# A change to a kernel

A Trainium2 kernel in raw Bass. Each change is traced through the code before it is run; then its result is given, and at the end why.

## The inputs

The reference program's inputs, by name, type and shape:

~~~text
L0_attn_x: float32 [4, 1024, 512]
L0_attn_norm1_w: float32 [512]
L0_attn_wq: float32 [512, 256]
L0_attn_wk: float32 [512, 256]
L0_attn_wv: float32 [512, 512]
L0_attn_w_ig: float32 [512, 8]
L0_attn_b_ig: float32 [8]
L0_attn_w_fg: float32 [512, 8]
L0_attn_b_fg: float32 [8]
L0_attn_w_og: float32 [512, 512]
L0_attn_mh_w: float32 [512]
L0_attn_w_out: float32 [512, 512]
L0_attn_norm2_w: float32 [512]
L0_attn_w_gate: float32 [512, 2048]
L0_attn_w_up: float32 [512, 2048]
L0_attn_w_down: float32 [2048, 512]
L0_ffn_lut: float32 [16]
L0_ffn_gate_idx: int32 [1376, 512]
L0_ffn_up_idx: int32 [1376, 512]
L0_ffn_down_idx: int32 [512, 1376]
~~~

## The kernel

This version passes the check below. Parts that the changes do not touch are left out, as marked.

~~~python
import concourse.bass as bass
from concourse import mybir
from contextlib import ExitStack
import numpy as np
P = 128
D = 512
KT = D // P
H = 8
DQ = 32
DV = 64
VS = DV + 1
G = 2
HG = H // G
BATCH, SEQ = 4, 1024
TOK = 512
NB = TOK // P
HALVES = SEQ // TOK
# ... lines 18 to 24 left out
UNITS = NB * G
# ... lines 26 to 78 left out
class Steps:
    def __init__(self, sem, per_pass, names, credit=0, ahead=0):
        self.sem, self.per_pass, self.names, self.credit, self.ahead = sem, per_pass, names, credit, ahead
    def of(self, at, k, name):
        n = len(self.names)
        step = self.names.index(name) + 1
        b, half = at
        const = (half * self.per_pass) * n + step + self.credit + self.ahead * n
        if isinstance(k, int):
            const, k = const + k * n, None
        value = b * (HALVES * self.per_pass * n) + const
        return value if k is None else value + k * n
    def before(self, at):
        return self.of(at, 0, self.names[0]) - 1
class FirstAhead(Steps):
    def __init__(self, sem, per_pass, names, early, credit=0):
        Steps.__init__(self, sem, per_pass, names, credit)
# ... lines 96 to 103 left out
class Tiles:
    def __init__(self, sems, per_pass, done):
        self.gate = Steps(sems["pe_gate"], per_pass, ["done"], credit=done)
        self.up = Steps(sems["pe_up"], per_pass, ["done"], credit=2 + done)
        self.down = Steps(sems["pe_down"], per_pass, ["done"], credit=2 + done)
        self.tanh = Steps(sems["act_tanh"], per_pass, ["done"], credit=done)
        self.hid = Steps(sems["act_hid"], per_pass, ["hi"], credit=done)
        self.gated = Steps(sems["vec_gate"], per_pass, ["done"], credit=1 + done)
        self.hm = Steps(sems["vec_hm"], per_pass, ["done"], credit=1 + done)
        self.low = Steps(sems["pool_hid"], per_pass, ["lo"], credit=1 + done)
def program(nc, x, w_attn, w_gates, norm1, b_gates, mh_w, norm2, w_mlp, lut, idx, out):
# ... lines 115 to 117 left out
    with ctx:
        def sb(name, shape, dt=f32):
            return ctx.enter_context(nc.sbuf_tensor(name, shape, dt))
        def sem(name):
            return ctx.enter_context(nc.semaphore(name))
        mlp_parts = nc.dram_tensor("mlp_parts", (NM, P, 6 * D), f32, kind="Internal").ap()
# ... lines 124 to 129 stand in the diff
        with nc.sbuf_tensor("look_w", [P, 16, D], f32) as look_w:
            pass
        with nc.sbuf_tensor("raw_mlp", [P, 4, 4 * D], f32) as raw_mlp:
            pass
        WVO = [sb(f"vo_w_{s}", [P, 2, KT, D], f32r) for s in ("hi", "lo")]
        WO = [sb(f"out_w_{s}", [P, KT, D], f32r) for s in ("hi", "lo")]
        WG = sb("gates_w", [P, KT, 2, 2 * H], f32r)
        with nc.sbuf_tensor("va_second", [P, NB * H * VS], f32) as va_second:
# ... lines 138 to 140 left out
        with nc.sbuf_tensor("first_rows", [P, 12, D], f32) as first_rows:
            pass
        W3 = sb("gud", [P, 2, 3, 2, D], f32r)
        XN = [sb(f"xn_{i}", [P, NB, D]) for i in range(2)]
        XH = [[sb(f"act{i}_{s}", [P, KT, TOK], f32r) for s in ("hi", "lo")] for i in range(2)]
        th = sb("th", [P, TOK])
        hm = sb("hm", [P, TOK])
# ... lines 148 to 154 stand in the diff
        ar = sb("ar", [P, HG, P])
        ex = sb("ex", [P, HG, P])
        ct = sb("ct", [P, HG, P])
        vw = sb("vw", [P, 2, HG, VS])
        tt = sb("tt", [P, HG, VS])
        hr = sb("hr", [P, H, VS])
        hn = sb("hn", [P, H, DV])
        kv = sb("kv", [P, G, HG, VS])
        kvc = sb("kvc", [P, G, VS])
        MX = sb("MX", [P, H, P], f32r)
        AL = sb("AL", [P, TOK], f32r)
        mhl = sb("mhl", [P, TOK])
# ... lines 167 to 202 left out
        def ah(at):
            flat = (hr if here(at, SECOND) else hn)[0:H, :, :].rearrange("p a b -> p (a b)")
            return flat[:, 0:TOK].bitcast(f32r)
        def qn(at, i):
            if here(at, SECOND):
                return th[:, i % 2 * H * DQ:(i % 2 + 1) * H * DQ]
            return vw[:, :, :, :].rearrange("p a b c -> p (a b c)")[:, i % 2 * H * DQ:(i % 2 + 1) * H * DQ]
        def va_(at):
# ... lines 211 to 218 stand in the diff
        ix = raw_gu[:, 0, :].rearrange("p (a n) -> p a n", a=2).bitcast(i32)
        yz = raw_gu[:, 1, :].rearrange("p (a n) -> p a n", a=2)
        xn_first = first_rows[:, 0:NB, :]
        ar2, ex2, ct2, qbd2 = [first_rows[:, NB + i, :].rearrange("p (h n) -> p h n", h=HG) for i in range(4)]
# ... lines 223 to 229 left out
        ACC = [ctx.enter_context(nc.psum_tensor(f"acc{i}", [P, D], f32)) for i in range(NB)]
        GB = ctx.enter_context(nc.psum_tensor("gate_bank", [P, TOK], f32))
        UB = ctx.enter_context(nc.psum_tensor("up_bank", [P, TOK], f32))
        A = ctx.enter_context(nc.psum_tensor("bank_a", [P, TOK], f32))
        B = ctx.enter_context(nc.psum_tensor("bank_b", [P, TOK], f32))
        AB = [B, A]
# ... lines 236 to 252 left out
        ld_wg = sem("ld_wg")
        ld_wr = [sem(f"ld_wr{i}") for i in range(2)]
# ... lines 255 to 260 stand in the diff
        look_b0 = sem("look_b0")
        look_act = sem("look_act")
# ... lines 263 to 282 left out
        pe_unit = FirstAhead(sem("pe_unit"), UNITS, ["exponents", "scores", "values", "state"], 2, credit=1)
        pe_hoT = Steps(sem("pe_hoT"), NB, ["done"])
        pe_out = Steps(sem("pe_out"), NB, ["done"])
        pe_h2T = Steps(sem("pe_h2T"), NB, ["done"])
# ... lines 287 to 293 stand in the diff
        act_hoT = Steps(sem("act_hoT"), NB, ["hi"])
        act_h2T = Steps(sem("act_h2T"), NB, ["hi"])
        act_xT = Steps(sem("act_xT"), NB, ["hi"], ahead=NB)
        ROWS = ["natural", "summed", "scaled", "biased", "m0", "g0", "cum", "a", "a_hi", "a_lo", "max", "m_hi", "m_lo",
# ... lines 298 to 303 stand in the diff
        vec_x1 = Steps(sem("vec_x1"), NB, ["x1", "stats", "mv", "ms", "ms2"])
        vec_h2 = Steps(sem("vec_h2"), NB, ["done"])
        vec_h2S = Steps(sem("vec_h2S"), NB, ["scaled"])
        vec_h2T = Steps(sem("vec_h2T"), NB, ["lo"], credit=1)
# ... lines 308 to 310 left out
        vec_xT = Steps(sem("vec_xT"), NB, ["lo"], ahead=NB)
        vec_out = Steps(sem("vec_out"), NB, ["done"], credit=1)
        pool_mx = Steps(sem("pool_mx"), NB, ["done"], credit=1)
        act_qbd = Steps(sem("act_qbd"), UNITS, ["h0", "h1", "h2", "h3"])
        pool_vw = Steps(sem("pool_vw"), UNITS, ["done"])
# ... lines 316 to 318 left out
        vec_rest = Steps(sem("vec_rest"), 2 * NB, ["done"], credit=1 - BATCH * HALVES * 2 * NB)
# ... lines 320 to 329 left out
        MLP = Tiles(tile_sems, NM, 0)
        GHO = Tiles(tile_sems, NF, BATCH * HALVES * (NM - NF))
        POOL_CONSTS = 14
        IDENT_DONE = 3
        FIRST, SECOND, TAIL = (0, 0), (0, 1), (BATCH, 0)
        def here(at, place):
            return isinstance(at[0], int) and at == place
        def previous(at):
            return at[0], at[1] - 1
# ... lines 339 to 376 left out
        def pick(at, u, even, odd):
            return odd if here(at, FIRST) and u % 2 else even
        def xt_bank(at, i):
            return ACC[2 + i % 2] if here(at, FIRST) else (B, A, GB, UB)[i]
        def ho_bank(at, i):
# ... lines 382 to 387 stand in the diff
            return WQ[s] if kind == 0 else WVO[s][:, kind - 1, :, :] if kind < 3 else WO[s]
        def loads(of, at, t):
# ... lines 390 to 392 left out
            done = BATCH * HALVES * (NM - NF) // 2
# ... lines 394 to 397 left out
        def tiles_left(e, steps, at):
            if not here(at, FIRST):
                e.wait_ge(steps.sem, steps.before(previous(at)))
        def wait(e, steps, at, k, name="done"):
            e.wait_ge(steps.sem, steps.of(at, k, name))
        block = ctx.enter_context(nc.Block())
        @block.sync
        def _(sp):
# ... lines 406 to 413 left out
            for dst, src in ((n1[:], norm1), (lt[:], lut), (n2[:], norm2), (gb[:], b_gates)):
                sp.dma_start(dst, src).then_inc(ld_const, 16)
            sp.dma_start(raw_dn[:, 0:KT * 2 * H], w_gates).then_inc(ld_wg, 16)
            def load_w(kind):
                for z in range(2):
                    dst = XN[1][:, 2 * z:2 * z + 2, :].rearrange("p k n -> p (k n)") if kind == 1 else raw_gu[:, z, :]
                    sp.dma_start(dst, w_attn[2 * kind + z]).then_inc((ld_wv if kind == 1 else ld_wr)[z], 16)
# ... lines 421 to 428 left out
            def load_mlp(m):
                dst = raw_part(m).rearrange("p g n -> p (g n)")
                sp.dma_start(dst, w_mlp[m]).then_inc(ld_mlp[m % 4], 16)
# ... lines 432 to 441 left out
            def load_gu(of, at, t):
                z = slot(of, at, t)
                sp.wait_ge(of.up.sem, of.up.of(at, t, "done") - 2)
                src = (mlp_parts if of is MLP else ghost_parts)[t, :, 0:4 * D]
                sp.dma_start(W3[:, z, 0:2, :, :].rearrange("p g z n -> p (g z n)").bitcast(f32), src).then_inc(ld_gu[z], 16)
            def load_dn(of, at, t):
                z = slot(of, at, t)
                sp.wait_ge(of.down.sem, of.down.of(at, t, "done") - 2)
                src = (mlp_parts if of is MLP else ghost_parts)[t, :, 4 * D:6 * D]
                sp.dma_start(W3[:, z, 2, :, :].rearrange("p z n -> p (z n)").bitcast(f32), src).then_inc(ld_dn[z], 16)
# ... lines 452 to 462 left out
            def store_xt(n, parts):
                for s in range(2):
                    src = parts[s][:, :, :].rearrange("p k n -> p (k n)").bitcast(f32)
                    if isinstance(n, int):
                        dst = xt_parts[n, s]
                    else:
                        dst = xt_parts[bass.ds(n, 1), s].rearrange("a p n -> (a p) n")
                    sp.dma_start(dst, src).then_inc(st_xt, 16)
# ... lines 471 to 476 stand in the diff
            sp.dma_start(xn_first, rows_of(x, TOK)).then_inc(ld_x[1], 16)
# ... lines 478 to 482 left out
            load_w(3)
# ... lines 484 to 489 stand in the diff
            wait(sp, pe_v, SECOND, NB - 1)
# ... lines 491 to 497 left out
            def tiles(at):
                b, half = at
                mb = previous(at)
# ... lines 501 to 506 stand in the diff
                            store_dn(t - 1)
                        if 1 <= t and t + 3 < NM:
                            load_mlp(t + 3)
                    elif t + 1 < NM:
                        load_gu(MLP, mb, t + 1)
                    elif here(at, TAIL):
# ... lines 513 to 518 left out
                    if t == 0 and not here(at, SECOND):
                        wait(sp, vec_out, previous(mb), NB - 1)
                        sp.sem_inc(sp_passed, 1)
                        first = (b * HALVES + half) * TOK + -2 * TOK
                        sp.dma_start(rows_of(mlp_rows, first), XN[1 - half][:]).then_inc(st_mlp[1 - half], 16)
                        if not here(at, TAIL):
                            pair_stored(sp, at, span_of(kind)[0] - 1)
                            sp.sem_inc(sp_passed, 1)
                            reload_vo(2)
# ... lines 528 to 533 stand in the diff
                            reload_vo(1)
                        upto = uppers_by(kind, t) if t == NM - 1 else uppers_by(kind, t - 1) if t else 0
# ... lines 536 to 538 left out
                    if here(at, TAIL):
# ... lines 540 to 544 left out
                    if t == 11:
                        wait(sp, vec_x1, at, NB - 1, "x1")
                        sp.sem_inc(sp_passed, 1)
                        sp.dma_start(rows_of(x1_rows, (b * HALVES + half) * TOK), XN[half][:]).then_inc(st_x1, 16)
# ... lines 549 to 566 left out
            sp.wait_ge(ld_vo[0], 32 + 32 * HALVES * (BATCH - 1))
            sp.wait_ge(ld_vo[1], 32 * HALVES * (BATCH - 1))
            sp.wait_ge(st_xt, 32 * (BATCH * HALVES - 1))
            sp.wait_ge(st_x1, 16 * BATCH * HALVES)
            blocks = [(BATCH + n // HALVES, n % HALVES) for n in range(BATCH * HALVES)]
            for n, at in enumerate(blocks):
                half = at[1]
                for t in range(NF):
# ... lines 575 to 587 left out
                    if t == 3:
                        if n:
                            wait(sp, vec_out, blocks[n - 1], NB - 1)
                            sp.dma_start(rows_of(out, (n - 1) * TOK), rest[1 - half]).then_inc(st_out[1 - half], 16)
# ... lines 592 to 597 left out
                    if t == 5:
                        sp.wait_ge(vec_rest.sem, vec_rest.before(at))
                        sp.dma_start(rest[2], rows_of(x1_rows, n * TOK)).then_inc(ld_rest[1], 16)
                    if t == 6:
# ... lines 602 to 604 left out
                        sp.dma_start(rest[3], rows_of(mlp_rows, n * TOK)).then_inc(ld_rest[2], 16)
# ... lines 606 to 613 left out
        def _(pe):
            pe.sem_inc(pe_unit.sem, 1)
            pe.sem_inc(MLP.up.sem, 2)
            pe.sem_inc(MLP.down.sem, 2)
            def split(dst, lhs, rhs, first=True, last=True):
                for k, (l, r) in enumerate(zip(lhs, rhs)):
                    for n, (a, c) in enumerate(((0, 0), (0, 1), (1, 0))):
                        mm = pe.matmul(dst, l[a], r[c], start=first and k == 0 and n == 0,
# ... lines 622 to 626 left out
            def toks(i):
                return slice(i * P, (i + 1) * P)
            def proj(at, n, begin=0, end=3 * KT):
# ... lines 630 to 639 left out
                elif n < 2:
                    wait(pe, vec_xT, previous(at), NB - 2 + n, "lo")
# ... lines 642 to 647 left out
                for c in range(begin, end):
                    k, (a, w) = c // 3, ((0, 0), (0, 1), (1, 0))[c % 3]
                    mm = pe.matmul(pj_bank(at, n)[:], XH[at[1]][a][:, k, toks(i)], w_part(w, kind)[:, k, :],
                                   start=c == 0, stop=c == 3 * KT - 1)
                if end == 3 * KT:
                    mm.then_inc((pe_qk, pe_v, pe_o)[kind].sem, 1)
            def transposes(dst, srcs, stage):
                for k, s in enumerate(srcs):
                    mm = pe.transpose(dst[:, k * P:(k + 1) * P], s, ident[:])
                mm.then_inc(stage.sem, 1)
# ... lines 658 to 664 stand in the diff
                           + [kn_(at)[:, i, g * P:(g + 1) * P] for g in range(G)], pe_qkT)
            def unit_1(at, u):
                j, g = u // G, u % G
# ... lines 668 to 672 left out
                elif here(at, FIRST):
                    if u >= 2:
                        wait(pe, vec_unit, at, u - 2, "heads")
                elif u >= 4 and u % 2 == 1 or u == 3:
                    wait(pe, vec_hoT, at, u // 2 - 1, "lo")
                else:
# ... lines 679 to 699 stand in the diff
                mm.then_inc(pe_unit.sem, 1)
            def unit_3(at, u):
                j, g = u // G, u % G
                wait(pe, vec_unit, at, u, "before")
                wait(pe, pool_vw, at, u)
                for h in range(HG):
                    mm = pe.matmul(pick(at, u, B, ACC[1])[h * DQ:(h + 1) * DQ, 0:VS], kn_(at)[:, j, g * P + h * DQ:g * P + (h + 1) * DQ],
                                   vw[:, u % 2, h, :], start=True, stop=True, tile_position=(0, h * DQ))
                mm.then_inc(pe_unit.sem, 1)
            def ho_T(at, i):
                wait(pe, vec_norm, at, i, "gated")
                if not here(at, FIRST):
                    wait(pe, vec_unit, at, min(2 * i + 2, UNITS - 1), "heads")
                elif i == 0:
                    wait(pe, vec_rows, SECOND, 0, "summed")
# ... lines 715 to 721 stand in the diff
                wait(pe, vec_hoT, at, NB - 1, "lo")
                if here(at, FIRST):
                    if i == 0:
                        wait(pe, vec_unit, at, UNITS - 1, "update")
                        wait(pe, act_v, SECOND, NB - 1)
                        pe.wait_ge(pool_w, 2)
                elif i == 0:
                    wait(pe, vec_unit, at, UNITS - 1, "update")
                elif i >= 2:
                    wait(pe, vec_x1, at, i - 2, "x1")
                split((ACC[i] if here(at, FIRST) else AB[i % 2])[:], [pair(XH[at[1]], S_, k, toks(i)) for k in range(KT)],
# ... lines 733 to 743 left out
            def x_T(at, i, src):
# ... lines 745 to 747 left out
                elif here(at, FIRST):
                    if i >= 2:
                        wait(pe, vec_xT, at, i - 2, "lo")
                elif i < 2:
                    wait(pe, vec_h2S, at, i + 2, "scaled")
                else:
                    wait(pe, MLP.gated if i == 2 else MLP.hm, previous(at), NM - 1)
                transposes(xt_bank(at, i), [src[:, i, k * P:(k + 1) * P] for k in range(KT)], pe_xT)
            def gate(of, at, t, act, stage=None):
                z = slot(of, at, t)
                if of is MLP and here(at, FIRST):
                    pe.wait_ge(mlp_lo[0], t + 1)
# ... lines 760 to 766 stand in the diff
                    if of is MLP:
                        wait(pe, vec_h2T, at, NB - 1, "lo")
                        if not stage:
                            wait(pe, vec_xT, at, NB - 1, "lo")
                    elif here(at, TAIL):
                        wait(pe, vec_xT, previous(at), NB - 1, "lo")
                    else:
                        n = (at[0] - BATCH) * HALVES + at[1]
                        pe.wait_ge(ld_xt[n % 2], 32 * ((n + 1) // 2))
                    pe.sem_inc(pe_passed, 1)
                split(GB[:], [(W3[:, z, 0, 0, toks(k)], W3[:, z, 0, 1, toks(k)]) for k in range(KT)],
# ... lines 778 to 786 left out
            def down(of, at, t, last):
# ... lines 788 to 800 left out
                wait(pe, of.low, at, t, "lo")
                for i in range(NB):
                    mm = pe.matmul(ACC[i][:], HH[1][:, toks(i)], W3[:, z, 2, 0, :], start=False, stop=t == last)
                mm.then_inc(of.down.sem, 1)
            def gates(at):
                if here(at, FIRST):
                    pe.wait_ge(vec_w, KT)
                wait(pe, vec_xT, previous(at), NB - 1, "lo")
# ... lines 809 to 811 left out
                for k in range(KT):
                    pe.matmul(UB[0:4 * H, :], WG[:, k, :, :], XH[at[1]][0][:, k, :], start=k == 0, stop=False)
                    mm = pe.matmul(UB[0:2 * H, :], WG[:, k, 0, :], XH[at[1]][1][:, k, :], start=False, stop=k == KT - 1)
                mm.then_inc(pe_gates.sem, 1)
            def natural(at):
                wait(pe, act_gates, at, 0, "logits")
                pe.sem_inc(pe_passed, 1)
                for i in range(NB):
                    mm = pe.transpose(UB[:, i * 4 * H:(i + 1) * 4 * H], gts(at)[:, toks(i)], ident[0:4 * H, 0:4 * H])
                mm.then_inc(pe_gates.sem, 1)
            def gate_rows(at):
                wait(pe, act_gates, at, 0, "log")
                if here(at, SECOND):
                    wait(pe, vec_hoT, FIRST, NB - 2, "lo")
                pe.sem_inc(pe_passed, 1)
                for i in range(NB):
                    mm = pe.transpose(UB[0:40, toks(i)], gt[:, i, :], ident[:])
                mm.then_inc(pe_gates.sem, 1)
            def factors(at):
# ... lines 831 to 835 left out
                for g in range(G):
                    c = NB * RW + g * NB
                    mm = pe.matmul(UB[:, c:c + NB], rep[:, g * HG:(g + 1) * HG, :], rwe[0:H, P - 1::P],
# ... lines 839 to 907 left out
            for u in range(UNITS):
                if u + 1 < UNITS:
                    unit_1(FIRST, u + 1)
                if u == 0:
                    gates(SECOND)
                elif u < 7:
# ... lines 914 to 922 stand in the diff
                if u in (3, 5, 7):
                    ho_T(FIRST, u // 2 - 1)
# ... lines 925 to 956 left out
        def _(act):
            def x_T(at, i):
                wait(act, pe_xT, at, i)
                if not here(at, PRE) and not here(at, FIRST):
                    wait(act, MLP.up, previous(at), NM - 1)
                act.activation(XH[1 - at[1] % 2][0][:, :, i * P:(i + 1) * P], xt_bank(at, i)[:].rearrange("p (k n) -> p k n", k=KT),
                               ACT.Copy).then_inc(act_xT.sem, 1)
            def tanh(of, at, t, stage=None):
# ... lines 965 to 967 left out
                act.wait_ge(of.hm.sem, of.hm.of(at, t, "done") - 1)
                act.activation(th[:], GB[:], ACT.Tanh, scale=0.5).then_inc(of.tanh.sem, 1)
            def hid(of, at, t):
                wait(act, of.hm, at, t)
                act.wait_ge(of.down.sem, of.down.of(at, t, "done") - 1)
                act.activation(HH[0][:], hm[:], ACT.Copy).then_inc(of.hid.sem, 1)
# ... lines 974 to 1046 left out
            def upper(at, n):
# ... lines 1048 to 1050 left out
                act.activation(pair[:, 0, :].bitcast(f32r), level_of(n, 2), ACT.Copy).then_inc(ghost_hi, 1)
# ... lines 1052 to 1059 left out
            def logits(at):
# ... lines 1061 to 1063 left out
                act.activation(gts(at)[:, :], UB[0:4 * H, :], ACT.Copy).then_inc(act_gates.sem, 1)
# ... lines 1065 to 1072 left out
            def gate_rows(at):
# ... lines 1074 to 1076 left out
                elif here(at, SECOND):
                    act.wait_ge(pe_unit.sem, pe_unit.before(at))
                else:
                    act.wait_ge(st_mlp[1 - at[1]], at[0] * 16)
                act.activation(rows(at)[1], UB[32:40, :], ACT.Copy).then_inc(act_gates.sem, 1)
            def a_high(at):
                wait(act, vec_rows, at, 0, "a_hi")
                act.activation(AL[64:64 + H, :], ah(at).bitcast(f32), ACT.Copy).then_inc(act_gates.sem, 1)
# ... lines 1085 to 1088 left out
            def qk(at, i):
# ... lines 1090 to 1094 left out
                elif not here(at, SECOND):
                    act.wait_ge(pe_unit.sem, pe_unit.before(at))
                act.activation(qn(at, i), bank[:, 0:H * DQ], ACT.Copy, scale=R1[:, 1, i:i + 1]).then_inc(act_qk.sem, 1)
# ... lines 1098 to 1107 stand in the diff
                    act.wait_ge(pool_ones, 1)
                act.activation(va_(at)[:, i * H * VS:(i + 1) * H * VS].rearrange("p (h d) -> p h d", h=H)[:, :, 0:DV],
                               pj_bank(at, NB + i)[:].rearrange("p (h d) -> p h d", h=H), ACT.Copy,
# ... lines 1111 to 1118 left out
            def front(at):
# ... lines 1120 to 1147 left out
                    o(at, i)
                if here(at, FIRST):
# ... lines 1150 to 1165 stand in the diff
                if u == 0:
                    wait(act, pe_gates, at, 0, "factors")
                act.activation(pick(at, u, ex, ex2)[:, :, :], pick(at, u, ar, ar2)[:, :, :], ACT.Exp).then_inc(act_unit.sem, 1)
            def ho_T(at, i):
                wait(act, pe_hoT, at, i)
                act.activation(XH[at[1]][0][:, :, i * P:(i + 1) * P], ho_bank(at, i)[:].rearrange("p (k n) -> p k n", k=KT),
                               ACT.Copy).then_inc(act_hoT.sem, 1)
            def units_first():
                at = SECOND
                qbd_(FIRST, 0)
# ... lines 1176 to 1181 stand in the diff
                        ho_T(FIRST, u // 2 - 2)
                    if u == 1:
                        logits(at)
                    if u == 2:
                        qk(at, 0)
# ... lines 1187 to 1194 stand in the diff
                        v(at, u - 6)
                ho_T(FIRST, 2)
# ... lines 1197 to 1203 left out
                for part in (0, 1):
                    mlp_hi_(0, part)
                exps(at)
                for i in range(NB):
# ... lines 1208 to 1210 left out
                    act.activation(XH[0][0][:, :, i * P:(i + 1) * P], ct[:, :, :] if i % 2 else qbd[:, :, :],
                                   ACT.Copy).then_inc(act_h2T.sem, 1)
# ... lines 1213 to 1215 left out
                for part in (0, 1):
                    mlp_hi_(1, part)
            def tiles(at):
                mb = previous(at)
                stage = None if here(at, TAIL) else at
                def h2_T(i):
                    wait(act, vec_h2S, at, i, "scaled")
# ... lines 1223 to 1230 stand in the diff
                        if here(at, SECOND) and t >= 2:
                            mlp_hi_(t, 1)
                    tanh(MLP, mb, t, stage)
                    if stage and t < UNITS:
# ... lines 1235 to 1242 left out
                    if looks(at) and not stage:
                        if t == 0:
                            act.wait_ge(ld_vo[0], 32 + 32 * HALVES * (BATCH - 1))
                            act.wait_ge(ld_vo[1], 32 * HALVES * (BATCH - 1))
# ... lines 1247 to 1254 stand in the diff
                        ho_T(at, NB - 1)
                    if looks(at):
# ... lines 1257 to 1264 left out
            with act.Fori(1, BATCH) as b:
                for half in range(HALVES):
# ... lines 1267 to 1278 left out
        def _(dve):
# ... lines 1280 to 1308 left out
            def gates_lo():
                for k in range(KT):
                    dve.wait_ge(act_w, k + 1)
                    dve.scalar_tensor_tensor(WG[:, k, 1, :], raw_dn[:, k * 2 * H:(k + 1) * 2 * H], n1[:, k:k + 1],
                                             WG[:, k, 0, :].bitcast(f32), ALU.mult, ALU.subtract).then_inc(vec_w, 1)
# ... lines 1314 to 1377 left out
                dve.wait_ge(of.low.sem, of.low.of(at, t, "lo") - 1)
# ... lines 1379 to 1400 left out
            def h2_scale(at, i):
# ... lines 1402 to 1405 left out
                dst = ct if i % 2 else qbd
                src = ACC[i] if here(at, FIRST) else AB[i % 2]
                dve.tensor_tensor(dst[:, :, :], src[:].rearrange("p (k n) -> p k n", k=KT),
                                  n2[:].unsqueeze(2).to_broadcast([P, KT, P]), ALU.mult).then_inc(vec_h2S.sem, 1)
            def h2_lo(at, i):
                dst = ct if i % 2 else qbd
# ... lines 1412 to 1420 left out
            def gate_sums(at):
                row.n[at[1]] = 0
                wait(dve, pe_gates, at, 0, "natural")
                both = UB[:, 0:NB * 4 * H].rearrange("p (i s n) -> p i s n", i=NB, s=2)
# ... lines 1425 to 1461 left out
            def gate_factors(at):
# ... lines 1463 to 1468 left out
                row(at, "keys", dve.tensor_tensor(rw[32:32 + H, :].rearrange(blocks, j=NB),
                                                  a_.rearrange(blocks, j=NB), end, ALU.subtract))
                row(at, "bound", dve.tensor_tensor(rw[64:64 + H, :], g_, mx[:, 1:], ALU.subtract))
                row(at, "carry", dve.tensor_copy(gcar[:], g_[:, TOK - 1:TOK]))
            def row_factors(at):
                wait(dve, pe_gates, at, 0, "factors")
                row(at, "factors", dve.tensor_copy(rn[:], UB[:, 0:NB * RW + G * NB]))
            def open_gate(at, i):
                wait(dve, act_o, at, i)
                if i == 0:
                    wait(dve, act_gates, at, 0, "exps")
                    wait(dve, vec_rows, at, 0, "factors")
                    if here(at, SECOND):
# ... lines 1482 to 1487 stand in the diff
                    ln_square(FIRST)
# ... lines 1489 to 1497 stand in the diff
                    x_T(FIRST, 1)
# ... lines 1499 to 1510 left out
            def unit_1(at, u):
                wait(dve, pe_unit, at, u, "exponents")
# ... lines 1513 to 1528 left out
            def weights(at, u):
                wait(dve, act_unit, at, u, "exp")
                wait(dve, pe_unit, at, u, "scores")
                dve.tensor_tensor(pick(at, u, ct, ct2)[:, :, :],
                                  pick(at, u, B, ACC[1])[:].rearrange("p (h n) -> p h n", h=HG),
                                  pick(at, u, ex, ex2)[:, :, :], ALU.mult).then_inc(vec_unit.sem, 1)
            def unit_2(at, u):
                j, g = u // G, u % G
                wait(dve, pe_unit, at, u, "values")
                if u:
                    wait(dve, vec_unit, at, u - 1, "state")
                dve.tensor_tensor(tt[:, :, :], pick(at, u, B, ACC[1])[:, 0:HG * VS].rearrange("p (h n) -> p h n", h=HG),
                                  factor(j, 0, g * HG, HG, VS), ALU.mult).then_inc(vec_unit.sem, 1)
                wait(dve, vec_unit, at, u, "before")
                dve.tensor_tensor(hr[:, g * HG:(g + 1) * HG, :],
                                  pick(at, u, A, ACC[0])[:].rearrange("p (h n) -> p h n", h=HG)[:, :, 0:VS],
                                  tt[:, :, :], ALU.add).then_inc(vec_unit.sem, 1)
            def unit_3(at, u):
                j, g = u // G, u % G
                wait(dve, pe_unit, at, u, "state")
# ... lines 1549 to 1553 left out
                dve.tensor_tensor(kv[:, g, :, :], kvc[:, g, :].unsqueeze(1).to_broadcast([P, HG, VS]),
                                  bdm[:].unsqueeze(2).to_broadcast([P, HG, VS]), ALU.mult).then_inc(vec_unit.sem, 1)
            def norm_1(at, j):
# ... lines 1557 to 1571 left out
                wait(dve, act_unit, at, min(2 * j + 2, UNITS - 1) if here(at, FIRST) else 2 * j + 1, "exp")
# ... lines 1573 to 1585 left out
            def ho_T(at, j):
                wait(dve, act_hoT, at, j, "hi")
                dve.tensor_tensor(XH[at[1]][1][:, :, j * P:(j + 1) * P], ho_bank(at, j)[:].rearrange("p (k n) -> p k n", k=KT),
                                  XH[at[1]][0][:, :, j * P:(j + 1) * P].bitcast(f32), ALU.subtract)\
                    .then_inc(vec_hoT.sem, 1)
            def clear_state(at):
                dve.wait_ge(pe_unit.sem, pe_unit.before(at))
                dve.memset(kv[:, :, :, :], 0.0).then_inc(vec_const, 1)
                dve.memset(kvc[:, :, :], 0.0).then_inc(vec_const, 1)
                dve.wait_ge(vec_const, at[0] * 2 + (9))
            def units_first():
                at = FIRST
                clear_state(at)
                unit_1(at, 0)
                for u in range(UNITS):
# ... lines 1601 to 1606 stand in the diff
                        norm_2(at, u // 2 - 1)
                    unit_2(at, u)
# ... lines 1609 to 1949 left out
~~~

## The check

Each version is built for the chip and then run in the instruction-level simulator with its race detector on. The run must end, and the outputs must be finite and agree with the reference within bounds. A version can fail by a data race, a semaphore race, a deadlock, NaN or inf, wrong values, a read of memory that it has not written, or a refusal by the build. The simulator fills memory that was never written with NaN and refuses most reads of bytes that still belong to an earlier tile. The race detector takes semaphore waits and drains, with what follows from them, as order. Queue order serves between TensorE's matmuls and transposes, except in the row-tile case below; on another engine it does not order a compute instruction's write after an earlier compute instruction's read, whatever the distance. It also counts as data races, when nothing orders them, two engines on one PSUM bank and 32-partition quadrant, reads included; two matmuls from different row tiles of one tiling mode into one bank and quadrant; and two Pool instructions in which different Q7 cores both read or both write the same 16 partitions, the cores being counted from each operand's start partition. A wait on an engine's compute instruction covers its earlier compute instructions. Most reads of SBUF or PSUM bytes last written under another tensor's name are refused, padding included.

## Change 1, to the kernel above

~~~diff
--- before.py
+++ after.py
@@ -124,6 +124,7 @@
         ghost_parts = nc.dram_tensor("ghost_parts", (NFP, P, 6 * D), f32, kind="Internal").ap()
         xt_parts = nc.dram_tensor("xt_parts", (BATCH * HALVES, 2, P, KT * TOK), f32, kind="Internal").ap()
         vo_parts = nc.dram_tensor("vo_parts", (2, 2, P, KT * D), f32, kind="Internal").ap()
+        qk_parts = nc.dram_tensor("qk_parts", (4, NB, P, G * P), f32, kind="Internal").ap()
         x1_rows = nc.dram_tensor("x1_rows", (BATCH * SEQ, D), f32, kind="Internal").ap()
         mlp_rows = nc.dram_tensor("mlp_rows", (BATCH * SEQ, D), f32, kind="Internal").ap()
         WQ = [sb(f"qk_w_{s}", [P, KT, D], f32r) for s in ("hi", "lo")]
@@ -148,7 +149,8 @@
         with nc.sbuf_tensor("kn_first", [P, NB, H * DQ], f32) as kn_first:
             pass
         HH = [sb(f"hidden_{s}", [P, TOK], f32r) for s in ("hi", "lo")]
-        qkT = sb("qkT", [P, 2, G, TOK])
+        qT = sb("qT", [P, G, TOK])
+        stack = sb("stack", [P, 2, 2, HG * P], f32r)
         kn = sb("kn", [P, NB, H * DQ])
         va = sb("va", [P, NB * H * VS + P - VS])
         qbd = sb("qbd", [P, HG, P])
@@ -211,8 +213,8 @@
             return va_second if here(at, SECOND) else va
         def kn_(at):
             return kn_first if here(at, FIRST) else kn
-        def qkT_of(at):
-            return qkT_first if here(at, FIRST) else qkT
+        def qT_of(at):
+            return qkT_first[:, 0, :, :] if here(at, FIRST) else qT
         qkT_first = first_rows[:, 8:12, :].rearrange("p (z g) n -> p z g n", z=2)
         rwe = ex[:, :, :].rearrange("p a b -> p (a b)")
         to = [th, hm]
@@ -255,6 +257,8 @@
         ld_wv = [sem(f"ld_wv{i}") for i in range(2)]
         ld_vo = [sem(f"ld_vo{i}") for i in range(2)]
         st_vo = sem("st_vo")
+        st_qk = sem("st_qk")
+        ld_qk = [sem(f"ld_qk{i}") for i in range(2)]
         ld_idx = [sem(f"ld_idx{i}") for i in range(2)]
         st_w = sem("st_w")
         st_pad = sem("st_pad")
@@ -287,7 +291,7 @@
         pe_xT = Steps(sem("pe_xT"), NB, ["done"], ahead=NB)
         act_gates = Steps(sem("act_gates"), 1, ["logits", "tanh_i", "tanh_f", "exp", "log", "f_rows", "a_hi", "exps0", "exps1", "exps"])
         act_qk = Steps(sem("act_qk"), NB, ["q", "k"])
-        act_qkT = Steps(sem("act_qkT"), NB, ["q", "k"])
+        act_qkT = Steps(sem("act_qkT"), NB, ["part", "done"])
         act_v = Steps(sem("act_v"), NB, ["done"])
         act_o = Steps(sem("act_o"), NB, ["done"])
         act_unit = Steps(sem("act_unit"), UNITS, ["exp"])
@@ -298,6 +302,7 @@
                 "inter", "keys", "bound", "carry", "factors"]
         vec_rows = Steps(sem("vec_rows"), 1, ROWS)
         vec_o = Steps(sem("vec_o"), NB, ["done"])
+        vec_qkT = Steps(sem("vec_qkT"), NB, ["lo"], credit=-NB)
         vec_unit = FirstAhead(sem("vec_unit"), UNITS, ["masked", "weights", "before", "heads", "update", "state"], 1)
         vec_norm = Steps(sem("vec_norm"), NB, ["size", "floor", "inverse", "divided", "squares", "sums", "mean", "scaled", "gated"])
         vec_hoT = Steps(sem("vec_hoT"), NB, ["lo"])
@@ -382,6 +387,10 @@
             return A if not here(at, FIRST) else UB if i < NB - 1 else GB
         def pj_bank(at, n):
             return ACC[2 + n % 2] if here(at, SECOND) and n < 2 * NB else AB[n % 2]
+        def stacked(at, chunks):
+            return at[0] * (HALVES * NB * 32) + ((at[1] - 1) * NB + chunks) * 32
+        def stack_loaded(at, u):
+            return at[0] * (HALVES * NB * 96) + ((at[1] - 1) * NB + u // 2 + 1) * 96
         def raw_w(kind, k):
             return XN[1][:, k, :] if kind == 1 else raw_gu[:, k // 2, (k % 2) * D:(k % 2 + 1) * D]
         def w_part(s, kind):
@@ -471,6 +480,22 @@
             def load_xt(n, s):
                 dst = XH[n % 2][s][:, :, :].rearrange("p k n -> p (k n)").bitcast(f32)
                 sp.dma_start(dst, xt_parts[n, s]).then_inc(ld_xt[n % 2], 16)
+            def store_qk(at, i):
+                wait(sp, vec_qkT, at, i, "lo")
+                for part in range(2):
+                    src = stack[:, i % 2, part, :].bitcast(f32).rearrange("p (z n) -> p z n", z=2)
+                    sp.dma_start(qk_parts[part::2, i].rearrange("z p n -> p z n"), src).then_inc(st_qk, 16)
+            def load_qk(at, u):
+                i, g = u // G, u % G
+                if u < 2:
+                    sp.wait_ge(st_qk, stacked(at, NB - 1 + u))
+                else:
+                    wait(sp, pe_unit, at, u - 2, "scores")
+                for r, parts in enumerate((slice(0, 3, 2), slice(0, 4, 3), slice(1, 3))):
+                    dst = stack[r * DQ:(r + 1) * DQ, u % 2, :, :].bitcast(f32).rearrange("d z (h n) -> d z h n", h=HG)
+                    src = qk_parts[parts, i, :, g * P:(g + 1) * P].rearrange("z (h d) n -> d z h n", h=HG)
+                    for z in range(2):
+                        sp.dma_start(dst[:, z], src[:, z]).then_inc(ld_qk[u % 2], 16)
             for kind in (0, 1):
                 load_w(kind)
             sp.dma_start(mhb[:], mh_w).then_inc(ld_mh, 16)
@@ -484,6 +509,10 @@
             store_vo(2)
             wait(sp, vec_xT, FIRST, NB - 1, "lo")
             store_xt(1, XH[1])
+            for i in range(NB):
+                store_qk(SECOND, i)
+            for u in range(2):
+                load_qk(SECOND, u)
             wait(sp, vec_norm, FIRST, NB - 1, "gated")
             sp.dma_start(XN[1][:], xn_first).then_inc(ld_copy, 16)
             sp.wait_ge(st_vo, 64)
@@ -501,6 +530,8 @@
                 kind = look_kind(at)
                 stored = span_of(kind)[0]
                 for t in range(NM):
+                    if not here(at, TAIL) and 1 <= t < UNITS - 1:
+                        load_qk(at, t + 1)
                     if here(at, SECOND):
                         store_gu(t)
                         if t:
@@ -528,6 +559,10 @@
                             wait(sp, vec_xT, mb, NB - 1, "lo")
                             sp.sem_inc(sp_passed, 1)
                             store_xt(b * HALVES + half, XH[half])
+                            for i in range(NB):
+                                store_qk(at, i)
+                            for u in range(2):
+                                load_qk(at, u)
                     if looks(at):
                         if t == NM - 1 and kind < 2:
                             sp.wait_ge(look_vec, in_vec(at, span_of(kind)[1] - 1, STEPS_V))
@@ -658,7 +693,9 @@
             def q_k_T(at, i):
                 wait(pe, act_qk, at, i, "k")
                 if i:
-                    wait(pe, act_qkT, at, i - 1, "k")
+                    wait(pe, act_qkT, at, i - 1, "done")
+                    if not here(at, FIRST):
+                        wait(pe, vec_qkT, at, i - 1, "lo")
                 else:
                     tiles_left(pe, MLP.gated, at)
                 transposes(GB, [qn(at, i)[:, g * P:(g + 1) * P] for g in range(G)]
@@ -679,21 +716,27 @@
                     wait(pe, vec_unit, at, u - 1, "heads")
                 pe.matmul(pick(at, u, A, ACC[0])[:], AL[:, toks(j)], MX[:, g * HG:(g + 1) * HG, :], start=True, stop=True)\
                     .then_inc(pe_unit.sem, 1)
-                wait(pe, act_qbd, at, u, "h3")
-                wait(pe, act_qkT, at, NB - 1, "k")
                 if here(at, FIRST):
+                    wait(pe, act_qbd, at, u, "h3")
+                    wait(pe, act_qkT, at, NB - 1, "done")
                     if u >= 2:
                         wait(pe, vec_unit, at, u - 2, "update")
-                elif u:
+                    pe.matmul(pick(at, u, B, ACC[1])[:], qkT_first[:, 1, g, toks(j)], pick(at, u, qbd, qbd2)[:, :, :],
+                              start=True, stop=True).then_inc(pe_unit.sem, 1)
+                    return
+                pe.wait_ge(ld_qk[u % 2], stack_loaded(at, u))
+                if u:
                     wait(pe, vec_unit, at, u - 1, "update")
-                pe.matmul(pick(at, u, B, ACC[1])[:], qkT_of(at)[:, 1, g, toks(j)], pick(at, u, qbd, qbd2)[:, :, :], start=True, stop=True)\
-                    .then_inc(pe_unit.sem, 1)
+                for h in range(HG):
+                    mm = pe.matmul(B[:, toks(h)], stack[0:3 * DQ, u % 2, 1, toks(h)], stack[0:3 * DQ, u % 2, 0, toks(h)],
+                                   start=True, stop=True)
+                mm.then_inc(pe_unit.sem, 1)
             def unit_2(at, u):
                 j, g = u // G, u % G
                 wait(pe, vec_unit, at, u, "weights")
                 if u >= 2:
                     wait(pe, vec_unit, at, u - 2, "state")
-                pe.matmul(pick(at, u, B, ACC[1])[:, 0:HG * VS], qkT_of(at)[:, 0, g, toks(j)], kv[:, g, :, :], start=True, stop=True)
+                pe.matmul(pick(at, u, B, ACC[1])[:, 0:HG * VS], qT_of(at)[:, g, toks(j)], kv[:, g, :, :], start=True, stop=True)
                 for h in range(HG):
                     c = (j * H + g * HG + h) * VS
                     mm = pe.matmul(pick(at, u, A, ACC[0])[:, h * P:h * P + VS], pick(at, u, ct, ct2)[:, h, :], va_(at)[:, c:c + VS], start=True, stop=True)
@@ -715,7 +758,8 @@
                 elif i < NB - 1:
                     wait(pe, vec_hoT, at, i - 1, "lo")
                 else:
-                    wait(pe, act_qkT, SECOND, NB - 1, "k")
+                    wait(pe, act_qkT, SECOND, NB - 1, "done")
+                    wait(pe, vec_qkT, SECOND, NB - 1, "lo")
                 f = hn[:, :, :].rearrange("p h d -> p (h d)")
                 transposes(ho_bank(at, i), [f[:, k * P:(k + 1) * P] for k in range(KT)], pe_hoT)
             def out_proj(at, i):
@@ -760,7 +804,8 @@
                 else:
                     pe.wait_ge(ld_gu[z], loads(of, at, t))
                 if t == 0 and stage:
-                    wait(pe, act_qkT, stage, NB - 1, "k")
+                    wait(pe, act_qkT, stage, NB - 1, "done")
+                    wait(pe, vec_qkT, stage, NB - 1, "lo")
                 else:
                     wait(pe, of.gated, at, t - 1)
                 if t == 0:
@@ -914,9 +959,9 @@
                     proj(SECOND, u - 1, 0, 9)
                 if u == 2:
                     natural(SECOND)
+                unit_2(FIRST, u)
                 if 3 <= u < 7:
                     q_k_T(SECOND, u - 3)
-                unit_2(FIRST, u)
                 if 0 < u < 7:
                     proj(SECOND, u - 1, 9)
                 unit_3(FIRST, u)
@@ -1098,10 +1143,15 @@
                 act.activation(kn_(at)[:, i, :], bank[:, H * DQ:], ACT.Copy, scale=R1[:, 0, i:i + 1]).then_inc(act_qk.sem, 1)
             def qkT_(at, i):
                 wait(act, pe_qkT, at, i)
-                for z in range(2):
-                    act.activation(qkT_of(at)[:, z, :, i * P:(i + 1) * P],
-                                   GB[:, z * G * P:(z + 1) * G * P].rearrange("p (g n) -> p g n", g=G),
-                                   ACT.Copy).then_inc(act_qkT.sem, 1)
+                both = GB[:, :].rearrange("p (z g n) -> p z g n", z=2, g=G)
+                if here(at, FIRST):
+                    for z in range(2):
+                        act.activation(qkT_first[:, z, :, i * P:(i + 1) * P], both[:, z], ACT.Copy).then_inc(act_qkT.sem, 1)
+                    return
+                if i >= 2:
+                    act.wait_ge(st_qk, stacked(at, i - 1))
+                act.activation(stack[:, i % 2, 0, :], GB[:], ACT.Copy).then_inc(act_qkT.sem, 1)
+                act.activation(qT[:, :, i * P:(i + 1) * P], both[:, 0], ACT.Copy).then_inc(act_qkT.sem, 1)
             def v(at, i):
                 wait(act, pe_v, at, i)
                 if i == 0 and here(at, SECOND):
@@ -1150,16 +1200,11 @@
                     weights_hi(3)
             def qbd_(at, u):
                 j, g = u // G, u % G
-                if here(at, FIRST):
-                    if u >= 2:
-                        wait(act, pe_unit, at, u - 2, "scores")
-                elif u:
-                    wait(act, pe_unit, at, u - 1, "scores")
-                else:
-                    wait(act, vec_h2T, previous(at), NB - 1, "lo")
-                wait(act, act_qkT, at, j, "q")
+                if u >= 2:
+                    wait(act, pe_unit, at, u - 2, "scores")
+                wait(act, act_qkT, at, j, "part")
                 for h in range(HG):
-                    act.activation(pick(at, u, qbd, qbd2)[:, h, :], qkT_of(at)[:, 0, g, j * P:(j + 1) * P], ACT.Copy,
+                    act.activation(pick(at, u, qbd, qbd2)[:, h, :], qkT_first[:, 0, g, j * P:(j + 1) * P], ACT.Copy,
                                    scale=bdm[:, h:h + 1]).then_inc(act_qbd.sem, 1)
             def unit(at, u):
                 wait(act, vec_unit, at, u, "masked")
@@ -1176,6 +1221,8 @@
                 qbd_(FIRST, 1)
                 for u in range(UNITS):
                     unit(FIRST, u)
+                    if u in (4, 5, 6, 7):
+                        qkT_(at, u - 4)
                     if u + 2 < UNITS:
                         qbd_(FIRST, u + 2)
                     if u in (4, 6):
@@ -1187,8 +1234,6 @@
                     if u == 3:
                         qk(at, 1)
                         gate_logs(at)
-                    if u in (4, 5, 6, 7):
-                        qkT_(at, u - 4)
                     if u in (4, 5):
                         qk(at, u - 2)
                     if u in (6, 7):
@@ -1223,8 +1268,6 @@
                     wait(act, pe_out, at, i)
                     act.activation(XH[at[1]][0][:, :, i * P:(i + 1) * P], ct[:, :, :] if i % 2 else qbd[:, :, :],
                                    ACT.Copy).then_inc(act_h2T.sem, 1)
-                if stage:
-                    qbd_(at, 0)
                 for t in range(NM):
                     if t:
                         hid(MLP, mb, t - 1)
@@ -1247,8 +1290,6 @@
                         look_up(at, PLANS[look_kind(at)][t][1])
                     if not stage:
                         continue
-                    if t + 1 < UNITS:
-                        qbd_(at, t + 1)
                     if t in (2, 4, 6):
                         ho_T(at, t // 2 - 1)
                     if t == 8:
@@ -1482,6 +1523,10 @@
                         dve.wait_ge(st_x1, 16)
                 dve.scalar_tensor_tensor(og(at[1])[:, i, :], to[i % 2][:], 1.0, mhb[:], ALU.add, ALU.mult)\
                     .then_inc(vec_o.sem, 1)
+            def qkT_lo(at, i):
+                wait(dve, act_qkT, at, i, "done")
+                dve.tensor_tensor(stack[:, i % 2, 1, :], GB[:], stack[:, i % 2, 0, :].bitcast(f32), ALU.subtract)\
+                    .then_inc(vec_qkT.sem, 1)
             def front(at):
                 gate_sums(at)
                 if here(at, FIRST):
@@ -1489,9 +1534,15 @@
                     ln_apply(FIRST, xn_first, 1)
                     weights_lo(2)
                 else:
+                    qkT_lo(at, 0)
+                    qkT_lo(at, 1)
                     dve.wait_ge(st_mlp[1 - at[1]], at[0] * 16)
                 gate_sum(at)
+                if not here(at, FIRST):
+                    qkT_lo(at, 2)
                 gate_maxima(at)
+                if not here(at, FIRST):
+                    qkT_lo(at, 3)
                 gate_factors(at)
                 if here(at, FIRST):
                     x_T(FIRST, 0)
@@ -1601,6 +1652,8 @@
                     if u + 1 < UNITS:
                         unit_1(at, u + 1)
                     weights(at, u)
+                    if u in (4, 5, 6, 7):
+                        qkT_lo(SECOND, u - 4)
                     if u in (2, 4, 6):
                         norm_1(at, u // 2 - 1)
                     if u in (3, 5, 7):
~~~

### Trace

1. The hunks, in order.
- `qk_parts` is a new DRAM tensor (4, NB, P, G*P).
- `qkT` becomes `qT` [P, G, TOK] plus `stack` [P, 2, 2, 512] in f32r.
- `qT_of` replaces `qkT_of`.
- New semaphores are `st_qk` and `ld_qk[2]`. `act_qkT` steps become "part" and "done", and `vec_qkT` is added with credit -NB.
- Helpers `stacked` and `stack_loaded` give counts.
- SP gains `store_qk` and `load_qk`, called before the SECOND tiles, at tile t, and in the later passes at `t == 0`.
- PE: `q_k_T` waits on `vec_qkT`; scores outside FIRST become four K=96 matmuls into B; `ho_T` and `gate` wait on both steps; in the FIRST loop `unit_2` moves ahead of `q_k_T`.
- ACT: `qkT_` copies GB to `stack` part 0 and to `qT`; `qbd_` remains for FIRST only; `qkT_` moves earlier in `units_first`.
- DVE: `qkT_lo` writes `stack` part 1, in `front` and `units_first`.

2. Space: `qkT` held 2*2*512*4 = 8192 bytes per partition. `qT` holds 4096 and `stack` 8192, so growth is 4096 bytes. The full allocation list is left out, so no total can be formed.

3. Does the layout reproduce q.k? `qk_parts[part::2, i]` selects indices part and part+2, and z runs over q and k. Thus 0 is q hi, 1 q lo, 2 k hi, 3 k lo. `slice(0, 3, 2)` gives (q hi, k hi), `slice(0, 4, 3)` gives (q hi, k lo), and `slice(1, 3)` gives (q lo, k hi). These fill rows 0-31, 32-63 and 64-95. `stack[0:3 * DQ, u % 2, 1, toks(h)]` is k for head h and part 0 is q. The product is hi*hi + hi*lo + lo*hi for each head, with out partition = key, as the former `qkT_of(at)[:, 1, ...]` lhsT gave. Only lo*lo is dropped. The arithmetic closes.

4. Are four `start=True` matmuls in one B bank harmful? Each clears bits, not data, over the bank, as the Trainium skill's PSUM page states, and none accumulates afterwards. Columns 0-127, 128-255, 256-383 and 384-511 stay intact. All four start at partition 0, so they share one row position. This closes.

5. Do the new load counts fit? One `load_qk` issues 3*2 DMAs, 96 increments, on `ld_qk[u % 2]`. At (0,1), `stack_loaded` gives 96 for u=0 and u=1, 192 for u=2, and 384 for u=7. At (1,0) it gives 8*96 - 4*96 + 96 = 480 for u=0, following four loads of the slot. Load u=2 waits for `pe_unit` scores 0, whose matmul waited for all of load 0. So one slot never has two load groups in flight. `vec_qkT` at (0,1), i=0 is 4+1-4 = 1, right for the first increment.

6. Can the FIRST loop deadlock? At PE u=4: `unit_1(5)`, `unit_2(4)`, then `q_k_T(1)`, which needs `act_qkT` 0 "done" and `vec_qkT` 0. ACT at u=4 does `unit(4)`, then `qkT_(0)`, fed by `q_k_T(0)` issued at PE u=3. DVE at u=4 does `unit_1(5)`, `weights(4)`, `qkT_lo(0)`. `unit_2(4)` on PE needs only weights 4 among its shown unit waits, so DVE and PE both advance. `q_k_T(3)` at PE u=6 needs `act_qk` 3, done by ACT at u=5, and lo 2, done at u=6. No cycle appears in the printed lines.

7. GB is read by ACT twice and then by DVE. `qkT_lo` waits "done", which follows both ACT reads; the next transposes wait for "done" and "lo". The last chunk is released by the new waits in `ho_T` and `gate`. The bank is covered.

8. The staging use of `stack`, SECOND pass: chunks 0 and 2 use slot 0, and 1 and 3 use slot 1. Each `store_qk` waits `vec_qkT` i "lo" and issues two DMAs, each `.then_inc(st_qk, 16)`, so a chunk is worth 32. All chunks share `st_qk`; it has no slot index.

9. Reuse of slot 0: `qkT_(at, 2)` does `act.wait_ge(st_qk, stacked(at, 1))`, value 32, then overwrites `stack[:, 0, 0, :]`. Can anything but chunk 0's stores have raised it? SP runs `store_qk(0)` then `store_qk(1)` and waits only for `vec_qkT`, never for `st_qk` between them. `q_k_T(2)` itself waits for `vec_qkT` 1, and `qkT_(2)` waits for that transpose. So store 1 is free to be issued before this ACT wait, and up to 64 increments can be pending against a threshold of 32.

10. Does queue order rescue it? The Trainium skill's DMA page says completion is not FIFO per issuing engine, and that two DMAs in flight sharing one semaphore can pass an intermediate threshold before the first has landed. Chunk 1's engine increments can fill part of the 32 while a chunk 0 DMA is still reading slot 0. The wait therefore can be met by different increments, and the overwrite in slot 0 is unprotected.

11. The same shape recurs. `qkT_(at, 3)` waits for 64 while chunk 2's store can be in flight, since `q_k_T(3)` waits for `vec_qkT` 2. `load_qk(SECOND, 0)` waits `stacked(at, NB - 1)` = 96 after SP has already issued all four stores, worth 128. It overwrites slot 0 and reads chunk 0 from DRAM. Only `load_qk(SECOND, 1)`, at 128, waits for a full count. Here the ambiguity is fixed by SP program order: all 128 increments are issued before the wait for 96.

12. Does some other line separate the stores? Between the four `store_qk` calls and the two loads the diff shows nothing else on SP, and each call's only wait is on `vec_qkT`. The suspicion stays open and becomes the finding. For contrast, `ld_qk` in step 5 is split by slot and gated by scores, which avoids it.

13. The remaining places. `qbd_` in FIRST waits "part" of `act_qkT`, index 0, matching the q copy. `qT` is written for all chunks before "done" reaches PE, and `ld_qk` is reached only after all stores, hence after `vec_qkT` 3, which followed "done" 3. `load_qk` at t from 1 to 6 covers u=2..7. No further fault shows.

14. Weighing: arithmetic, banks, load counts and progress hold. The one fault is `st_qk` with intermediate thresholds 32, 64 and 96 while later stores increment it. Data hazards on `stack` and `qk_parts` follow from it, but the first complaint is expected at the semaphore itself, in the first SECOND pass. The forecast is a semaphore race. The residual chance of passing rests on a checker that would treat one queue's stores as completing in order.

Verdict before the run: it fails with a semaphore race (chance of passing: 14 in 100).

### Result

The version failed with a semaphore race.

~~~text
SemaphoreRace: Activation (I-10543) waits for semaphore $141 st_qk >= 32, which can be met by SP (I-88) (incremented it to 16), SP (I-89) (incremented it to 32) and also by SP (I-91) (incremented it to 48), SP (I-92) (incremented it to 64): on hardware the wait may pass after either.
~~~

## Trying a fix

Step 9 found it: I-88 and I-89 fit chunk 0's two stores, which reach the 32 that Activation's I-10543 awaits. I-91 and I-92, chunk 1's, raise the same `st_qk` to 64 unordered. Each `stack` slot needs its own count, also for `load_qk`'s 96.

~~~diff
--- before.py
+++ after.py
@@ -258,5 +258,5 @@
         ld_vo = [sem(f"ld_vo{i}") for i in range(2)]
         st_vo = sem("st_vo")
-        st_qk = sem("st_qk")
+        st_qk = [sem(f"st_qk{i}") for i in range(2)]
         ld_qk = [sem(f"ld_qk{i}") for i in range(2)]
         ld_idx = [sem(f"ld_idx{i}") for i in range(2)]
@@ -389,5 +389,5 @@
             return ACC[2 + n % 2] if here(at, SECOND) and n < 2 * NB else AB[n % 2]
         def stacked(at, chunks):
-            return at[0] * (HALVES * NB * 32) + ((at[1] - 1) * NB + chunks) * 32
+            return at[0] * (HALVES * NB // 2 * 32) + ((at[1] - 1) * (NB // 2) + chunks) * 32
         def stack_loaded(at, u):
             return at[0] * (HALVES * NB * 96) + ((at[1] - 1) * NB + u // 2 + 1) * 96
@@ -485,9 +485,9 @@
                 for part in range(2):
                     src = stack[:, i % 2, part, :].bitcast(f32).rearrange("p (z n) -> p z n", z=2)
-                    sp.dma_start(qk_parts[part::2, i].rearrange("z p n -> p z n"), src).then_inc(st_qk, 16)
+                    sp.dma_start(qk_parts[part::2, i].rearrange("z p n -> p z n"), src).then_inc(st_qk[i % 2], 16)
             def load_qk(at, u):
                 i, g = u // G, u % G
                 if u < 2:
-                    sp.wait_ge(st_qk, stacked(at, NB - 1 + u))
+                    sp.wait_ge(st_qk[u % 2], stacked(at, NB // 2))
                 else:
                     wait(sp, pe_unit, at, u - 2, "scores")
@@ -1150,5 +1150,5 @@
                     return
                 if i >= 2:
-                    act.wait_ge(st_qk, stacked(at, i - 1))
+                    act.wait_ge(st_qk[i % 2], stacked(at, i // 2))
                 act.activation(stack[:, i % 2, 0, :], GB[:], ACT.Copy).then_inc(act_qkT.sem, 1)
                 act.activation(qT[:, :, i * P:(i + 1) * P], both[:, 0], ACT.Copy).then_inc(act_qkT.sem, 1)
~~~

Chunk 2's stores on slot 0 come after `vec_qkT` 2, which follows ACT's wait for 32; slot 1 is alike. `load_qk` now waits for all 64 of its slot. At (1, 0) the thresholds are 128 - 64 + 32 = 96 and 128, matching two chunks per slot and pass. The patch adds one semaphore. The main risk is a second fault hidden behind this early stop, in the later passes or the left-out lines. Chance of passing: 80 in 100.

The patched version passed the check.

The pass confirms the cause: both chunks' stores raised one semaphore. The patch cures the fault. The message names only ACT's wait for 32; no run isolated the `load_qk` hunk, though chunk 2's store also reads slot 0. Each wait now asks for the full count issued on its slot, so no needless order is added; one semaphore more is the price. The patched version was not run on a chip.

## Why change 1 failed

The rule is in the message and in the Trainium skill's DMA page: two DMAs in flight on one semaphore can fill an intermediate count before the first has landed. Before the change nothing stored these chunks: `qkT` had its own columns for each, so no slot was reused and no store had to be awaited.

On a chip, ACT could overwrite `stack[:, 0, 0, :]` while chunk 0's store still reads it. Not run.

The trace in hindsight. The forecast was right. Steps 9 and 10 decided it.

Step 11's "the ambiguity is fixed by SP program order" would be false if read as cured, though step 14 still counts 96 as a fault: the increments are only issued, and any 96 of 128 can meet the wait, so chunk 2's store, which reads slot 0, may be unfinished. The patched version waits on `st_qk[u % 2]` for 64 in that pass instead.

Step 6 is false in "needs only weights 4 among its shown unit waits": `unit_2(4)` also waits for `vec_unit` 2 "state". The passing run settles its question about deadlock, and step 2's about space, which rested on the left-out allocation list.

To carry over. When a change streams DMAs from alternating slots, check each intermediate wait on a shared completion semaphore. An increment that the wait does not count is safe if it is ordered after the wait, or after the increments that the wait counts. If it is ordered after neither, it can meet the count. One semaphore per slot cures this where, as here, each slot's next DMA is ordered after the wait for its last one; waiting for all that has been issued, or issuing the later DMA only after the wait, also does.
